# A change to a kernel

A Trainium2 kernel in Tile for eight cores. Each change is traced through the code before it is run; then its result is given, and at the end why.

## The inputs

From the reference program:

~~~python
kernel_name = 'mk_flamingo_gated_d1_seqx_r4_a2100c'
~~~

The reference program's inputs, by name, type and shape, before any split over the cores:

~~~text
x: bfloat16 [32, 128, 512]
ctx_512: bfloat16 [32, 128, 128]
g_xattn: bfloat16 [1]
g_ffn: bfloat16 [1]
L0_ffn_Wr: bfloat16 [512, 7]
L0_ffn_br: bfloat16 [7]
L0_ffn_gate_bias: bfloat16 [7]
L0_ffn_Wup: bfloat16 [7, 512, 512]
L0_ffn_bup: bfloat16 [7, 512]
L0_ffn_Wgate: bfloat16 [7, 512, 512]
L0_ffn_bgate: bfloat16 [7, 512]
L0_ffn_Wdown: bfloat16 [7, 512, 512]
L0_ffn_bdown: bfloat16 [7, 512]
L0_ffn_Wsu: bfloat16 [512, 512]
L0_ffn_bsu: bfloat16 [512]
L0_ffn_Wsg: bfloat16 [512, 512]
L0_ffn_bsg: bfloat16 [512]
L0_ffn_Wsd: bfloat16 [512, 512]
L0_ffn_bsd: bfloat16 [512]
~~~

## The kernel

This version passes the check below. Lines that stand in the diff are not repeated here, as marked.

~~~python
from contextlib import ExitStack
import concourse.bass as bass
import concourse.tile as tile
from concourse import dve_ops, mybir
from concourse.libnrt import PhysicalAddress, logical_to_physical_core_id
from concourse.replica_groups import get_dma_mask_from_physical
F32 = mybir.dt.float32
BF16 = mybir.dt.bfloat16
I32 = mybir.dt.int32
U32 = mybir.dt.uint32
U16 = mybir.dt.uint16
ACTF = mybir.ActivationFunctionType
ALU = mybir.AluOpType
AX = mybir.AxisListType
NB = 4
E = 7
def input_shard_spec():
# ... lines 18 to 39 stand in the diff
    out = outs[0]
    with ExitStack() as st:
        const = st.enter_context(tc.tile_pool(name="const", bufs=1))
        wpool = st.enter_context(tc.tile_pool(name="w", bufs=1))
        small = st.enter_context(tc.tile_pool(name="small", bufs=2))
        psp = st.enter_context(tc.tile_pool(name="psp", bufs=1, space=bass.MemoryType.PSUM))
        work = st.enter_context(tc.tile_pool(name="work", bufs=2))
        def pt(shape, dt, name):
            return psp.tile(shape, dt, name=name, tag="pt", bufs=2)
        def pbig(shape, name):
            return psp.tile(shape, F32, name=name, tag="big", bufs=2)
        def pacc(name):
            return psp.tile([128, 2, 512], F32, name=name, tag="acc", bufs=1)
        call = const.tile([128, NB, 128], BF16, name="call")
        nc.sync.dma_start(out=call[:], in_=ctx[:, :, :].rearrange("b t d -> t b d"))
        xs = []
        for b in range(NB):
            xt = const.tile([128, 512], BF16, name=f"x{b}")
            (nc.scalar if b % 2 == 0 else nc.sync).dma_start(out=xt[:], in_=x[b])
            xs.append(xt)
        gts = const.tile([128, 2], BF16, name="gts")
        rb = const.tile([128, 2, 8], BF16, name="rb")
        nc.gpsimd.memset(rb[:], -1.0e30)
        wr = const.tile([128, 4, 8], BF16, name="wr")
# ... lines 64 to 69 stand in the diff
        nc.sync.dma_start(out=rb[:, 0, 0:E], in_=ins["L0_ffn_br"][:].partition_broadcast(128))
        nc.sync.dma_start(out=rb[:, 1, 0:E], in_=ins["L0_ffn_gate_bias"][:].partition_broadcast(128))
        W = {}
        def load_w(key, ap):
            t = wpool.tile([128, 4, 512], BF16, name=f"w_{key[0]}_{key[1]}")
            nc.sync.dma_start(out=t[:], in_=ap.rearrange("(k p) n -> p k n", p=128))
            W[key] = t
        load_w(("u", 7), ins["L0_ffn_Wsu"][:, :])
        load_w(("g", 7), ins["L0_ffn_Wsg"][:, :])
        load_w(("d", 7), ins["L0_ffn_Wsd"][:, :])
        for e in range(E):
# ... lines 81 to 108 stand in the diff
            nc.gpsimd.memset(t[:], 1.0)
            nc.gpsimd.tensor_copy(t[:, :, 0:16], call[:, b, :].rearrange("p (k d) -> p k d", d=16))
            cp.append(t)
# ... lines 112 to 204 stand in the diff
        posm = [const.tile([128, 2, 8], F32, name=f"posm{g}") for g in range(2)]
# ... lines 206 to 259 stand in the diff
                for k in range(4):
                    nc.tensor.matmul(
# ... lines 262 to 316 stand in the diff
            for eng, nm in ((nc.tensor, "pe"), (nc.scalar, "act"), (nc.vector, "dve")):
                _, (n, n2) = nc.values_load_multi_w_load_instructions(
                    cnts[g][0:1, e, :], engines=[eng.engine], min_val=1, max_val=512,
                    skip_runtime_bounds_check_because=why)
                r = [eng.shape_register((i % 8) * 4 + k) for k in range(3)]
                eng.move_shape(r, [[(1, n)], [(1, n2)], [(1, n), (256, 4)]])
                regs[nm, g, e], regs[nm + "2", g, e], regs[nm + "4", g, e] = r
# ... lines 324 to 329 stand in the diff
                s["x"] = xTs[g]
                return
            load_regs(i, g, e)
            S = work.tile([128, 2, 256], BF16, name="S", bufs=3)
            for t in range(2):
                nc.gpsimd.tensor_scalar(
                    out=S[:, t, :], in0=iota256[:], scalar1=posm[g][:, t, e : e + 1], scalar2=None, op0=ALU.is_equal)
            ps = pt([128, 512], F32, "pst")
            nc.tensor.matmul(
                ps[:, 0:256], lhsT=sel[:, e, :], rhs=wpT[g][:].rearrange("p t c -> p (t c)"), start=True, stop=True)
            for c in range(2):
                for t in range(2):
                    nc.tensor.matmul(
                        ps[:, 256 + c : 257 + c], lhsT=S[:, t, c * 128 : (c + 1) * 128], rhs=wpb[g][:, t, e : e + 1],
                        start=(t == 0), stop=(t == 1))
            ST = work.tile([128, 2, 256], BF16, name="ST", bufs=5)
# ... lines 346 to 351 stand in the diff
            for m in range(4):
                for t in range(2):
                    nc.tensor.matmul(
                        dyn(px[:, m, :], "pe", g, e), lhsT=xns[g][:, t, m * 128 : (m + 1) * 128],
# ... lines 356 to 361 stand in the diff
            for m in range(4):
                for k in range(4):
                    nc.tensor.matmul(
                        dyn(p[:, m, :], "pe", g, e), lhsT=W[kind, e][:, k, m * 128 : (m + 1) * 128],
                        rhs=dyn(src[:, k, :], "pe", g, e), start=(k == 0), stop=(k == 3))
            return p
        def stage_u(i, g, e):
            s = state[i]
            p = ffn_up(i, g, e, "u", s["x"])
            s["u"] = work.tile([128, 4, 256], BF16, name="u", bufs=3)
            for m in range(4):
# ... lines 373 to 378 stand in the diff
            sg = work.tile([128, 4, 256], BF16, name="sg")
            for m in range(4):
# ... lines 381 to 394 stand in the diff
            accs[g] = pacc(f"acc{g}")
            return True
        accs = {}
        def stage_dn(i, g, e):
            s = state[i]
            gg = s["gg"]
            if e == 7:
                st0 = first(g)
                for t in range(2):
                    for k in range(4):
                        nc.tensor.matmul(
                            accs[g][:, t, :], lhsT=gg[:, k, t * 128 : (t + 1) * 128], rhs=W["d", 7][:, k, :],
                            start=st0 and k == 0, stop=False)
                    nc.tensor.matmul(accs[g][:, t, :], lhsT=wpT[g][:, t, :], rhs=bdn[:], start=False, stop=False)
                return
            y = work.tile([128, 2, 512], BF16, name="y", bufs=3)
            for c in range(2):
                py = pt([128, 512], F32, "py")
                for k in range(4):
                    o, w = py[:], W["d", e][:, k, :]
                    if c:
                        o, w = o.shape_from_register(regs["pe2", g, e]), w.shape_from_register(regs["pe2", g, e])
                    nc.tensor.matmul(
                        o, lhsT=gg[:, k, c * 128 : (c + 1) * 128], rhs=w, start=(k == 0), stop=(k == 3))
                if c == 0:
                    nc.scalar.mul(y[:, 0, :], py[:], s["pr"][:, 0:1])
                else:
                    r = regs["act2", g, e]
                    nc.scalar.activation(
                        y[:, 1, :].shape_from_register(r), py[:].shape_from_register(r), ACTF.Identity, scale=s["pr"][:, 1:2])
            s["y"] = y
        def stage_c(i, g, e, last, cc):
            s = state[i]
            if e == 7:
                return
            st0 = first(g)
            for t in range(2):
                for c in range(2):
                    o, w = accs[g][:, t, :], s["y"][:, c, :]
                    if c:
                        o, w = o.shape_from_register(regs["pe2", g, e]), w.shape_from_register(regs["pe2", g, e])
                    nc.tensor.matmul(
                        o, lhsT=s["ST"][:, c, t * 128 : (t + 1) * 128], rhs=w, start=st0 and c == 0,
                        stop=last and c == 1)
                if last:
                    finish_tile(g, t, cc)
        every = nc.dram_tensor("every", [2, 2, 7, 128, 512], BF16)
        o4 = out[:, :, :].rearrange("(r g b) t h -> g b r t h", g=2, b=2)
        ET = mybir.EngineType
        def finish_tile(g, t, cc):
            res = work.tile([128, 512], BF16, name="res")
            nc.vector.scalar_tensor_tensor(
                out=res[:], in0=accs[g][:, t, :], scalar=tg[:, 1:2], in1=x1s[g][:, t, :], op0=ALU.mult, op1=ALU.add)
            ev = every[g, t]
            recv = cc.sems[2 * g + t]
            for arm in tc.SwitchCoreId([ET.Pool, ET.SP], n=256):
                rank = arm.logical % 8
                base = arm.logical - rank
                if rank:
                    phys = logical_to_physical_core_id(base, arm.node_id_4)
                    pa = PhysicalAddress.from_phys(phys, node_id=arm.node_id_4)
                    mask = get_dma_mask_from_physical(arm.pa.phys, phys)
                    cc.remote_dma(
                        ev[rank - 1], res[:], remote_sem=recv, pid=pa.pnc, routing_id=pa.rid, dma_engine_mask=mask)
                else:
                    if g == 0 and t == 0:
                        cc.wait_entry_barrier(synchronizes=[every[:, :, :, :, :]])
                    n = 0
                    for r in range(1, 8):
                        sp = logical_to_physical_core_id(base + r, arm.node_id_4)
                        n += bin(get_dma_mask_from_physical(sp, arm.pa.phys)).count("1")
# ... lines 466 to 489 stand in the diff
            if i < N:
# ... lines 491 to 496 stand in the diff
            if j >= 0:
                g, e = jobs[j]
# ... lines 499 to 519 stand in the diff
~~~

## The check

Each version is built for the chip and then run in the instruction-level simulator with its race detector on. The run must end, and the outputs must be finite and agree with the reference within bounds. A version can fail by a data race, a semaphore race, a deadlock, NaN or inf, wrong values, a read of memory that it has not written, or a refusal by the build. The simulator fills memory that was never written with NaN and refuses most reads of bytes that still belong to an earlier tile. Tile gives a tile its slot at its first write; tiles of one tag take their slots in the order in which the code first writes them, while other ready work may be reordered; a deadlock over slots is found when the kernel is built.

## Change 1, to the kernel above

~~~diff
--- before.py
+++ after.py
@@ -18,22 +18,34 @@
     ax = ("core_a", "core_b", "hbm")
     return {"x": (ax, None, None), "ctx_512": (ax, None, None)}
 KLIM = 200.0
-def rsqrt(nc, pool, var, n, tag):
+def rsqrt(nc, pool, var, n, tag, res):
     v = pool.tile([128, n], F32, name=f"rs_v{tag}")
     y = pool.tile([128, n], F32, name=f"rs_y{tag}")
     t = pool.tile([128, n], F32, name=f"rs_t{tag}")
+    res.append(y)
     nc.vector.tensor_scalar(out=v[:], in0=var, scalar1=1e-5, scalar2=None, op0=ALU.add)
+    yield
     nc.vector.tensor_scalar(
         out=y[:].bitcast(I32), in0=v[:].bitcast(I32), scalar1=1, scalar2=None, op0=ALU.logical_shift_right
     )
+    yield
     nc.vector.tensor_scalar(
         out=y[:].bitcast(I32), in0=y[:].bitcast(I32), scalar1=-1.0, scalar2=float(0x5F3759DF), op0=ALU.mult, op1=ALU.add
     )
     for _ in range(2):
+        yield
         nc.vector.tensor_tensor(out=t[:], in0=y[:], in1=y[:], op=ALU.mult)
+        yield
         nc.vector.scalar_tensor_tensor(out=t[:], in0=t[:], scalar=-0.5, in1=v[:], op0=ALU.mult, op1=ALU.mult)
+        yield
         nc.vector.scalar_tensor_tensor(out=y[:], in0=t[:], scalar=1.5, in1=y[:], op0=ALU.add, op1=ALU.mult)
-    return y
+    yield
+def drain(*gens):
+    gens = list(gens)
+    while gens:
+        for g in list(gens):
+            if next(g, gens) is gens:
+                gens.remove(g)
 def kernel(tc: tile.TileContext, ins: dict, outs: list) -> None:
     nc = tc.nc
     x, ctx = ins["x"], ins["ctx_512"]
@@ -64,6 +76,7 @@
         bst = const.tile([64, 128], BF16, name="bst")
         bdn = const.tile([16, 512], BF16, name="bdn")
         nc.gpsimd.memset(wr[:], 0.0)
+        nc.gpsimd.memset(bdn[:], 0.0)
         nc.sync.dma_start(out=gts[:, 0:1], in_=ins["g_xattn"][:].partition_broadcast(128))
         nc.sync.dma_start(out=gts[:, 1:2], in_=ins["g_ffn"][:].partition_broadcast(128))
         nc.sync.dma_start(out=wr[:, :, 0:E], in_=ins["L0_ffn_Wr"][:, :].rearrange("(k p) e -> p k e", p=128))
@@ -81,28 +94,12 @@
             load_w(("u", e), ins["L0_ffn_Wup"][e])
             load_w(("g", e), ins["L0_ffn_Wgate"][e])
             load_w(("d", e), ins["L0_ffn_Wdown"][e])
-        def iota(shape, pattern, cm, name, dt=F32, base=0):
-            t = const.tile(shape, dt, name=name)
-            nc.gpsimd.iota(t[:], pattern=pattern, base=base, channel_multiplier=cm, allow_small_or_imprecise_dtypes=True)
-            return t
         onesb = const.tile([128, 256], BF16, name="onesb")
         nc.vector.memset(onesb[:], 1.0)
         ident = const.tile([128, 128], BF16, name="ident")
         nc.gpsimd.affine_select(
             out=ident[:], in_=onesb[:, 0:128], pattern=[[-1, 128]], compare_op=ALU.is_equal, fill=0.0, base=0,
             channel_multiplier=1)
-        ksq = work.tile([128, NB * 128], F32, name="ksq", tag="P")
-        nc.scalar.activation(ksq[:], call[:].rearrange("p b d -> p (b d)"), ACTF.Square)
-        kn = const.tile([128, 32], F32, name="kn")
-        nc.vector.tensor_reduce(out=kn[:], in_=ksq[:].rearrange("p (k d) -> p k d", d=16), axis=AX.X, op=ALU.add)
-        kok = const.tile([128, 32], BF16, name="kok")
-        nc.vector.tensor_scalar(out=kok[:], in0=kn[:], scalar1=KLIM, scalar2=None, op0=ALU.is_le)
-        pf = pt([128, 32], F32, "pf")
-        nc.tensor.matmul(pf[:], lhsT=onesb[:, 0:128], rhs=kok[:], start=True, stop=True)
-        kmin = const.tile([128, 1], F32, name="kmin")
-        nc.vector.tensor_reduce(out=kmin[:], in_=pf[:], axis=AX.X, op=ALU.min)
-        kflag = const.tile([128, 1], I32, name="kflag")
-        nc.vector.tensor_scalar(out=kflag[:], in0=kmin[:], scalar1=127.5, scalar2=None, op0=ALU.is_lt)
         xnp, cp, vvs = [], [], []
         for b in range(NB):
             t = const.tile([128, 8, 32], BF16, name=f"cp{b}")
@@ -112,93 +109,24 @@
             t = const.tile([128, 2, 4, 4, 32], BF16, name=f"xnp{b}")
             (nc.vector if b < 2 else nc.gpsimd).memset(t[:], 0.0)
             xnp.append(t)
-        def ln1_stats(bb, pool, tag):
-            mv = pool.tile([128, len(bb), 2], F32, name=f"mv{tag}")
-            for k, b in enumerate(bb):
-                bs = small.tile([128, 6], F32, name="bs")
-                nc.vector.bn_stats(bs[:], xs[b][:])
-                nc.vector.bn_aggr(mv[:, k, :], bs[:])
-            r = rsqrt(nc, pool, mv[:, :, 1], len(bb), tag)
-            return {b: (mv[:, k, 0:1], r[:, k : k + 1]) for k, b in enumerate(bb)}
-        def ln1(b, dst, stats):
-            for s in range(2):
-                nc.vector.tensor_scalar(
-                    out=dst[:, s, :, :, 0:16].rearrange("p g k d -> p k g d"),
-                    in0=xs[b][:, s * 256 : s * 256 + 256].rearrange("p (k g d) -> p k g d", g=4, d=16),
-                    scalar1=stats[b][0], scalar2=stats[b][1], op0=ALU.subtract, op1=ALU.mult,
-                )
-        def qk_transposes(b, xq):
-            kT = work.tile([128, 2, 128], BF16, name="kT", bufs=4)
-            qT = work.tile([128, 2, 4, 128], BF16, name="qT", bufs=4)
-            pk = pt([128, 2, 128], BF16, "pk")
-            for s in range(2):
-                nc.tensor.transpose(pk[:, s, :], cp[b][:, s * 4 : s * 4 + 4, :].rearrange("p k d -> p (k d)"), ident[:])
-            nc.vector.tensor_copy(kT[:], pk[:])
-            pq = pt([128, 2, 4, 128], BF16, "pq")
-            for s in range(2):
-                for g in range(4):
-                    nc.tensor.transpose(pq[:, s, g, :], xq[:, s, g].rearrange("p k d -> p (k d)"), ident[:])
-            nc.vector.tensor_copy(qT[:], pq[:])
-            return kT, qT
-        flag = nc.values_load(
-            kflag[0:1, 0:1], engines=[mybir.EngineType.PE, mybir.EngineType.DVE], min_val=0, max_val=1,
-            skip_runtime_bounds_check_because="a comparison writes 0 or 1")
-        with tc.If(flag > 0):
-            xq = work.tile([128, 2, 4, 4, 32], BF16, name="xq", tag="P")
-            nc.vector.memset(xq[:], 0.0)
-            slow = ln1_stats(range(NB), small, "s")
-            for b in range(NB):
-                ln1(b, xq, slow)
-                kT, qT = qk_transposes(b, xq)
-                for s in range(2):
-                    mneg = small.tile([128, 4, 4], F32, name="mneg")
-                    for j in range(4):
-                        ps = pt([128, 4, 128], F32, "ps")
-                        for g in range(4):
-                            nc.tensor.matmul(
-                                ps[:, g, :], lhsT=qT[32 * j : 32 * j + 16, s, g, :], rhs=kT[32 * j : 32 * j + 16, s, :],
-                                start=True, stop=True)
-                        nc.vector.tensor_reduce(out=mneg[:, :, j], in_=ps[:], axis=AX.X, op=ALU.max)
-                    nc.vector.tensor_scalar(
-                        out=xnp[b][:, s, :, :, 16], in0=mneg[:], scalar1=-1.0, scalar2=None, op0=ALU.mult)
         tg = const.tile([128, 2], F32, name="tg")
-        nc.scalar.activation(tg[:], gts[:], ACTF.Tanh)
         for b in range(NB):
-            t = const.tile([128, 8, 17], BF16, name=f"vv{b}")
-            nc.gpsimd.memset(t[:], 1.0)
+            vvs.append(const.tile([128, 8, 17], BF16, name=f"vv{b}"))
+            nc.gpsimd.memset(vvs[b][:], 1.0)
+        def make_vv(b):
             nc.gpsimd.tensor_scalar(
-                out=t[:, :, 0:16], in0=call[:, b, :].rearrange("p (k d) -> p k d", d=16), scalar1=tg[:, 0:1],
+                out=vvs[b][:, :, 0:16], in0=call[:, b, :].rearrange("p (k d) -> p k d", d=16), scalar1=tg[:, 0:1],
                 scalar2=None, op0=ALU.mult)
-            vvs.append(t)
         nc.scalar.dma_start(out=bst[0:28, :], in_=ins["L0_ffn_bup"][:, :].rearrange("e (k p) -> (e k) p", p=128))
         nc.scalar.dma_start(out=bst[28:32, :], in_=ins["L0_ffn_bsu"][:].rearrange("(k p) -> k p", p=128))
         nc.scalar.dma_start(out=bst[32:60, :], in_=ins["L0_ffn_bgate"][:, :].rearrange("e (k p) -> (e k) p", p=128))
         nc.scalar.dma_start(out=bst[60:64, :], in_=ins["L0_ffn_bsg"][:].rearrange("(k p) -> k p", p=128))
-        nc.gpsimd.memset(bdn[:], 0.0)
         nc.scalar.dma_start(out=bdn[0:7, :], in_=ins["L0_ffn_bdown"][:, :])
         nc.scalar.dma_start(out=bdn[7:8, :], in_=ins["L0_ffn_bsd"][:].rearrange("(o h) -> o h", o=1))
         ub = const.tile([128, 128], BF16, name="ub")
         bT = const.tile([128, 64], F32, name="bT")
-        iota8 = iota([128, 8], [[1, 8]], 0, "iota8")
-        iota256 = iota([128, 256], [[1, 256]], 0, "iota256", BF16)
-        slot = iota([128, 2], [[128, 2]], 1, "slot")
         sel = const.tile([16, E, 128], BF16, name="sel")
         ggs = [const.tile([128, 4, 256], BF16, name=f"gg{i}") for i in range(3)]
-        def moe_constants():
-            nc.gpsimd.affine_select(
-                out=ub[:], in_=onesb[:, 0:128], pattern=[[1, 128]], compare_op=ALU.is_gt, fill=0.0, base=0,
-                channel_multiplier=-1)
-            nc.vector.scalar_tensor_tensor(
-                out=ub[:], in0=ident[:], scalar=-1024.0, in1=ub[:], op0=ALU.mult, op1=ALU.add)
-            pb = pt([128, 64], BF16, "pb")
-            nc.tensor.transpose(pb[:], bst[:], ident[0:64, 0:64])
-            nc.vector.tensor_copy(bT[:], pb[:])
-            nc.gpsimd.memset(sel[:], 1.0)
-            nc.gpsimd.affine_select(
-                out=sel[:], in_=sel[:], pattern=[[-1, E], [0, 128]], compare_op=ALU.is_equal, fill=0.0, base=-8,
-                channel_multiplier=1)
-            for t in ggs:
-                nc.gpsimd.memset(t[:], 0.0)
         x1s = [const.tile([128, 2, 512], F32, name=f"x1_{g}") for g in range(2)]
         xns = [const.tile([128, 2, 512], BF16, name=f"xn_{g}") for g in range(2)]
         xTs = [const.tile([128, 4, 256], BF16, name=f"xT{g}") for g in range(2)]
@@ -206,54 +134,144 @@
         wpb = [const.tile([128, 2, 16], BF16, name=f"wpb{g}") for g in range(2)]
         wpT = [const.tile([16, 2, 128], BF16, name=f"wpT{g}") for g in range(2)]
         cnts = [const.tile([128, 8, 2], I32, name=f"cnt{g}") for g in range(2)]
-        Ps = {}
-        def scores(b):
-            kT, qT = qks[b]
-            Ps[b] = P = work.tile([128, 8, 512], BF16, name="P", tag="P")
+        dummy = const.tile([128, 1], F32, name="dummy")
+        iota8 = const.tile([128, 8], I32, name="iota8")
+        iota256 = const.tile([128, 256], BF16, name="iota256")
+        slot = const.tile([128, 2], F32, name="slot")
+        def pool_constants():
+            for t, pat, cm in ((iota8, [[1, 8]], 0), (iota256, [[1, 256]], 0), (slot, [[128, 2]], 1)):
+                nc.gpsimd.iota(t[:], pattern=pat, base=0, channel_multiplier=cm, allow_small_or_imprecise_dtypes=True)
+            nc.gpsimd.affine_select(
+                out=ub[:], in_=onesb[:, 0:128], pattern=[[1, 128]], compare_op=ALU.is_gt, fill=0.0, base=0,
+                channel_multiplier=-1)
+            nc.gpsimd.affine_select(
+                out=ub[:], in_=ub[:], pattern=[[1, 128]], compare_op=ALU.not_equal, fill=-1024.0, base=0,
+                channel_multiplier=-1)
+            for g in range(2):
+                nc.gpsimd.memset(wpb[g][:, :, 7:8], 1.0)
+            nc.gpsimd.memset(sel[:], 1.0)
+            nc.gpsimd.affine_select(
+                out=sel[:], in_=sel[:], pattern=[[-1, E], [0, 128]], compare_op=ALU.is_equal, fill=0.0, base=-8,
+                channel_multiplier=1)
+            for t in ggs:
+                nc.gpsimd.memset(t[:], 0.0)
+        mvs = {}
+        rs = {}
+        def bn(b, pool, tag=""):
+            bs = small.tile([128, 6], F32, name="bs", bufs=4)
+            nc.vector.bn_stats(bs[:], xs[b][:])
+            return bs
+        def aggr(b, bs, mv):
+            nc.vector.bn_aggr(mv[:, b % mv.shape[1], :], bs[:])
+        def ln1(b, dst, mv, r, ss=(0, 1)):
+            k = b % mv.shape[1]
+            for s in ss:
+                nc.vector.tensor_scalar(
+                    out=dst[:, s, :, :, 0:16].rearrange("p g k d -> p k g d"),
+                    in0=xs[b][:, s * 256 : s * 256 + 256].rearrange("p (k g d) -> p k g d", g=4, d=16),
+                    scalar1=mv[:, k, 0:1], scalar2=r[:, k : k + 1], op0=ALU.subtract, op1=ALU.mult,
+                )
+        kTs = [const.tile([128, 2, 128], BF16, name=f"kT{b}") for b in range(NB)]
+        qTs = [const.tile([128, 2, 4, 128], BF16, name=f"qT{b}") for b in range(NB)]
+        def k_pe(b):
+            pk = pt([128, 2, 128], BF16, "pk")
             for s in range(2):
-                for jp in range(2):
-                    sc = pbig([128, 2, 512], "sc")
-                    for jj in range(2):
-                        j = jp * 2 + jj
-                        nc.tensor.matmul(
-                            sc[:, jj, :], lhsT=kT[32 * j : 32 * j + 17, s, :],
-                            rhs=qT[32 * j : 32 * j + 17, s].rearrange("p g t -> p (g t)"), start=True, stop=True,
-                        )
-                    k0 = s * 4 + jp * 2
-                    nc.scalar.activation(P[:, k0 : k0 + 2, :], sc[:], ACTF.Exp, scale=0.25)
+                nc.tensor.transpose(pk[:, s, :], cp[b][:, s * 4 : s * 4 + 4, :].rearrange("p k d -> p (k d)"), ident[:])
+            return pk
+        def q_pe(b, xq):
+            pq = pt([128, 2, 4, 128], BF16, "pq")
+            for s in range(2):
+                for g in range(4):
+                    nc.tensor.transpose(pq[:, s, g, :], xq[:, s, g].rearrange("p k d -> p (k d)"), ident[:])
+            return pq
+        def slow_maxima():
+            xq = work.tile([128, 2, 4, 4, 32], BF16, name="xq", tag="P")
+            nc.vector.memset(xq[:], 0.0)
+            mv = small.tile([128, NB, 2], F32, name="mvs")
+            for b in range(NB):
+                aggr(b, bn(b, small), mv)
+            r = []
+            drain(rsqrt(nc, small, mv[:, :, 1], NB, "s", r))
+            for b in range(NB):
+                ln1(b, xq, mv, r[0])
+                pk = k_pe(b)
+                nc.vector.tensor_copy(kTs[b][:], pk[:])
+                pq = q_pe(b, xq)
+                nc.vector.tensor_copy(qTs[b][:], pq[:])
+                for s in range(2):
+                    mneg = small.tile([128, 4, 4], F32, name="mneg")
+                    for j in range(4):
+                        ps = pt([128, 4, 128], F32, "ps")
+                        for g in range(4):
+                            nc.tensor.matmul(
+                                ps[:, g, :], lhsT=qTs[b][32 * j : 32 * j + 16, s, g, :],
+                                rhs=kTs[b][32 * j : 32 * j + 16, s, :], start=True, stop=True)
+                        nc.vector.tensor_reduce(out=mneg[:, :, j], in_=ps[:], axis=AX.X, op=ALU.max)
+                    nc.vector.tensor_scalar(
+                        out=xnp[b][:, s, :, :, 16], in0=mneg[:], scalar1=-1.0, scalar2=None, op0=ALU.mult)
+        Ps = [None] * NB
+        def score(b, q):
+            s, jp = q // 2, q % 2
+            if q == 0:
+                Ps[b] = work.tile([128, 8, 512], BF16, name="P", tag="P")
+            sc = pbig([128, 2, 512], "sc")
+            for jj in range(2):
+                j = jp * 2 + jj
+                nc.tensor.matmul(
+                    sc[:, jj, :], lhsT=kTs[b][32 * j : 32 * j + 17, s, :],
+                    rhs=qTs[b][32 * j : 32 * j + 17, s].rearrange("p g t -> p (g t)"), start=True, stop=True,
+                )
+            k0 = s * 4 + jp * 2
+            nc.scalar.activation(Ps[b][:, k0 : k0 + 2, :], sc[:], ACTF.Exp, scale=0.25)
+        pos_ = {}
         def values(b):
-            P = Ps[b]
-            pa = pacc("po") if b < 2 else pbig([128, 2, 512], "po")
-            po = pa[:, :, 0:272].rearrange("p f (h d) -> p f h d", d=17)
+            pa = pacc("po")
+            pos_[b] = po = pa[:, :, 0:272].rearrange("p f (h d) -> p f h d", d=17)
             for k in range(8):
                 for g in range(4):
                     nc.tensor.matmul(
-                        po[:, k // 4, (k % 4) * 4 + g, :], lhsT=P[:, k, g * 128 : (g + 1) * 128],
+                        po[:, k // 4, (k % 4) * 4 + g, :], lhsT=Ps[b][:, k, g * 128 : (g + 1) * 128],
                         rhs=vvs[b][:, k, :], start=True, stop=True,
                     )
+        aos = {}
+        def g_norm(b):
+            po = pos_[b]
             rec = small.tile([128, 2, 16], F32, name="rec")
             nc.vector.reciprocal(rec[:], po[:, :, :, 16])
-            ao = work.tile([128, 512], F32, name="ao")
+            yield
+            aos[b] = ao = work.tile([128, 512], F32, name="ao")
             nc.vector.tensor_tensor(
                 out=ao[:].rearrange("p (f h d) -> p f h d", f=2, d=16),
                 in0=po[:, :, :, 0:16], in1=rec[:].unsqueeze(3).to_broadcast([128, 2, 16, 16]), op=ALU.mult,
             )
-            (nc.vector if b == 1 else nc.gpsimd).tensor_tensor(out=x1s[b // 2][:, b % 2, :], in0=ao[:], in1=xs[b][:], op=ALU.add)
-        def ln2(b):
+            yield
+        def g_ln2(b, lag=0):
             g, t = b // 2, b % 2
             x1, xT, xn2 = x1s[g][:, t, :], xTs[g], xns[g][:, t, :]
+            (nc.gpsimd if b > 1 else nc.vector).tensor_tensor(out=x1, in0=aos[b][:], in1=xs[b][:], op=ALU.add)
+            for _ in range(1 + lag):
+                yield
             mv2 = small.tile([128, 2], F32, name="mv2")
             bs2 = small.tile([128, 6], F32, name="bs2")
             nc.vector.bn_stats(bs2[:], x1)
+            yield
             nc.vector.bn_aggr(mv2[:], bs2[:])
-            rs2 = rsqrt(nc, small, mv2[:, 1:2], 1, "b")
+            yield
+            r = []
+            yield from rsqrt(nc, small, mv2[:, 1:2], 1, "b", r)
             nc.vector.tensor_scalar(
-                out=xn2, in0=x1, scalar1=mv2[:, 0:1], scalar2=rs2[:], op0=ALU.subtract, op1=ALU.mult)
+                out=xn2, in0=x1, scalar1=mv2[:, 0:1], scalar2=r[0][:], op0=ALU.subtract, op1=ALU.mult)
+            for _ in range(1 + lag):
+                yield
             px = pt([128, 4, 128], BF16, "px")
             for k in range(4):
                 nc.tensor.transpose(px[:, k, :], xn2[:, k * 128 : (k + 1) * 128], ident[:])
+            for _ in range(1 + lag):
+                yield
             nc.vector.tensor_copy(xT[:, :, t * 128 : (t + 1) * 128], px[:])
-        def router(g):
+            for _ in range(1 + lag):
+                yield
+        def g_router(g, lag=0):
             xT = xTs[g]
             pg = pt([128, 2, 8], F32, "pg")
             for t in range(2):
@@ -262,55 +280,79 @@
                         pg[:, t, :], lhsT=xT[:, k, t * 128 : (t + 1) * 128], rhs=wr[:, k, :],
                         start=(k == 0), stop=(k == 3),
                     )
+            for _ in range(1 + lag):
+                yield
             gate = small.tile([128, 2, 8], F32, name="gate")
             bg = small.tile([128, 2, 8], F32, name="bg")
             nc.vector.tensor_tensor(
                 out=gate[:], in0=pg[:], in1=rb[:, 0:1, :].to_broadcast([128, 2, 8]), op=ALU.add)
+            yield
             nc.vector.tensor_tensor(
                 out=bg[:], in0=gate[:], in1=rb[:, 1:2, :].to_broadcast([128, 2, 8]), op=ALU.add)
+            yield
             mx = small.tile([128, 2, 8], F32, name="mx")
             mi = small.tile([128, 2, 8], U32, name="mi")
             for t in range(2):
-                nc.vector.max_with_indices(mx[:, t, :], mi[:, t, :], bg[:, t, :])
-            mif = small.tile([128, 2, 2], F32, name="mif")
-            nc.vector.tensor_copy(mif[:], mi[:, :, 0:2])
+                nc.vector.max(out=mx[:, t, :], in_=bg[:, t, :])
+            yield
+            for t in range(2):
+                nc.vector.max_index(out=mi[:, t, :], in_max=mx[:, t, :], in_values=bg[:, t, :])
+            yield
             oh = small.tile([128, 2, 2, 8], F32, name="oh")
             nc.vector.tensor_tensor(
-                out=oh[:].rearrange("p t i e -> p (t i) e"), in0=iota8[:].unsqueeze(1).to_broadcast([128, 4, 8]),
-                in1=mif[:].rearrange("p t i -> p (t i)").unsqueeze(2).to_broadcast([128, 4, 8]), op=ALU.is_equal,
+                out=oh[:], in0=iota8[:].unsqueeze(1).unsqueeze(1).to_broadcast([128, 2, 2, 8]),
+                in1=mi[:, :, 0:2].bitcast(I32).unsqueeze(3).to_broadcast([128, 2, 2, 8]), op=ALU.is_equal,
             )
+            yield
             M = small.tile([128, 2, 8], BF16, name="M")
             nc.vector.tensor_tensor(out=M[:], in0=oh[:, :, 0, :], in1=oh[:, :, 1, :], op=ALU.add)
+            Mh = small.tile([128, 2, 8], F32, name="Mh")
+            yield
+            nc.vector.tensor_scalar(out=Mh[:], in0=M[:], scalar1=0.5, scalar2=None, op0=ALU.mult)
+            for _ in range(lag):
+                yield
             pp = pt([128, 3, 8], F32, "pp")
-            nc.tensor.matmul(pp[:, 2, :], lhsT=onesb[:, 0:128], rhs=M[:, 0, :], start=True, stop=False)
-            nc.tensor.matmul(pp[:, 2, :], lhsT=onesb[:, 0:128], rhs=M[:, 1, :], start=False, stop=True)
             nc.tensor.matmul(pp[:, 0, :], lhsT=ub[:], rhs=M[:, 0, :], start=True, stop=True)
             nc.tensor.matmul(pp[:, 1, :], lhsT=ub[:], rhs=M[:, 1, :], start=True, stop=False)
             nc.tensor.matmul(pp[:, 1, :], lhsT=onesb[:, 0:128], rhs=M[:, 0, :], start=False, stop=True)
-            big = small.tile([128, 8], F32, name="bigc")
-            nc.vector.tensor_scalar(out=cnts[g][:, :, 0], in0=pp[:, 2, :], scalar1=1.0, scalar2=None, op0=ALU.max)
-            nc.vector.tensor_scalar(
-                out=big[:], in0=pp[:, 2, :], scalar1=128.5, scalar2=511.0, op0=ALU.is_gt, op1=ALU.mult)
-            nc.vector.tensor_scalar(out=cnts[g][:, :, 1], in0=big[:], scalar1=1.0, scalar2=None, op0=ALU.add)
-            nc.vector.tensor_scalar(out=posm[g][:], in0=pp[:, 0:2, :], scalar1=1024.0, scalar2=None, op0=ALU.add)
-            nc.vector.tensor_copy(wpb[g][:, :, 8:16], posm[g][:])
-            Mh = small.tile([128, 2, 8], F32, name="Mh")
-            nc.vector.tensor_scalar(out=Mh[:], in0=M[:], scalar1=0.5, scalar2=None, op0=ALU.mult)
+            nc.tensor.matmul(pp[:, 2, :], lhsT=onesb[:, 0:128], rhs=M[:, 0, :], start=True, stop=False)
+            nc.tensor.matmul(pp[:, 2, :], lhsT=onesb[:, 0:128], rhs=M[:, 1, :], start=False, stop=True)
+            yield
             mg = small.tile([128, 2, 8], F32, name="mg")
             nc.vector.tensor_tensor(out=mg[:], in0=Mh[:], in1=gate[:], op=ALU.mult)
+            yield
             gs = small.tile([128, 2], F32, name="gs")
             nc.vector.tensor_reduce(out=gs[:], in_=mg[:], axis=AX.X, op=ALU.add)
+            for _ in range(1 + lag):
+                yield
+            nc.vector.tensor_scalar(out=posm[g][:], in0=pp[:, 0:2, :], scalar1=1024.0, scalar2=None, op0=ALU.add)
             z = small.tile([128, 2, 8], F32, name="z")
             nc.vector.tensor_tensor(
                 out=z[:], in0=gate[:], in1=gs[:].unsqueeze(2).to_broadcast([128, 2, 8]), op=ALU.subtract)
+            for _ in range(lag):
+                yield
             nc.scalar.activation(z[:], z[:], ACTF.Tanh)
+            yield
+            nc.vector.tensor_scalar(
+                out=wpb[g][:, :, 8:16], in0=pp[:, 0:2, :], scalar1=1024.0, scalar2=None, op0=ALU.add)
+            nc.vector.tensor_scalar(out=cnts[g][:, :, 0], in0=pp[:, 2, :], scalar1=1.0, scalar2=None, op0=ALU.max)
+            bigc = small.tile([128, 8], F32, name="bigc")
+            nc.vector.tensor_scalar(
+                out=bigc[:], in0=pp[:, 2, :], scalar1=128.5, scalar2=511.0, op0=ALU.is_gt, op1=ALU.mult)
+            for _ in range(1 + lag):
+                yield
+            nc.vector.tensor_scalar(out=cnts[g][:, :, 1], in0=bigc[:], scalar1=1.0, scalar2=None, op0=ALU.add)
             nc.vector.scalar_tensor_tensor(
-                out=wpb[g][:, :, 0:8], in0=z[:], scalar=1.0, in1=Mh[:], op0=ALU.add, op1=ALU.mult)
-            nc.vector.memset(wpb[g][:, :, 7:8], 1.0)
+                out=wpb[g][:, :, 0:7], in0=z[:, :, 0:7], scalar=1.0, in1=Mh[:, :, 0:7], op0=ALU.add, op1=ALU.mult)
+            for _ in range(1 + lag):
+                yield
             pw = pt([16, 2, 128], BF16, "pw")
             for t in range(2):
                 nc.tensor.transpose(pw[:, t, :], wpb[g][:, t, :], ident[:])
+            for _ in range(1 + lag):
+                yield
             nc.vector.tensor_copy(wpT[g][:], pw[:])
+            yield
         regs = {}
         def load_regs(i, g, e):
             why = "a count of 256 tokens, at least 1, and one of two constants"
@@ -324,6 +366,11 @@
         def dyn(ap, key, g, e):
             return ap if e == 7 else ap.shape_from_register(regs[key, g, e])
         state = {}
+        background = []
+        def bg(n=1):
+            for _ in range(n):
+                if background and next(background[0], background) is background:
+                    background.pop(0)
         def stage_d(i, g, e):
             s = state[i] = {}
             if e == 7:
@@ -346,6 +393,7 @@
             for c in range(2):
                 nc.vector.tensor_scalar(
                     out=ST[:, c, :], in0=ps[:, 0:256], scalar1=slot[:, c : c + 1], scalar2=None, op0=ALU.is_equal)
+                bg()
             pr = small.tile([128, 2], F32, name="pr", bufs=6)
             nc.vector.tensor_copy(pr[:], ps[:, 256:258])
             px = pbig([128, 4, 256], "pxg")
@@ -356,6 +404,7 @@
                         rhs=dyn(S[:, t, :], "pe", g, e), start=(t == 0), stop=(t == 1))
             xg = work.tile([128, 4, 256], BF16, name="xg", bufs=3)
             nc.vector.tensor_copy(dyn(xg[:], "dve4", g, e), dyn(px[:], "dve4", g, e))
+            bg()
             s["x"], s["ST"], s["pr"] = xg, ST, pr
         def ffn_up(i, g, e, kind, src):
             p = pbig([128, 4, 256], "p" + kind)
@@ -373,6 +422,7 @@
                 nc.vector.tensor_scalar(
                     out=dyn(s["u"][:, m, :], "dve", g, e), in0=dyn(p[:, m, :], "dve", g, e),
                     scalar1=bT[:, e * 4 + m : e * 4 + m + 1], scalar2=None, op0=ALU.add)
+                bg()
         def stage_g(i, g, e):
             s = state[i]
             p = ffn_up(i, g, e, "g", s["u"])
@@ -381,14 +431,19 @@
                 nc.scalar.activation(
                     dyn(sg[:, m, :], "act", g, e), dyn(p[:, m, :], "act", g, e), ACTF.Silu,
                     bias=bT[:, 32 + e * 4 + m : 33 + e * 4 + m])
+            s["sg"] = sg
+        def stage_m(i, g, e):
+            s = state[i]
+            sg = s["sg"]
             s["gg"] = gg = ggs[i % 3]
-            if e == 7:
-                nc.vector.tensor_tensor(out=gg[:], in0=sg[:], in1=s["u"][:], op=ALU.mult)
-            else:
-                for m in range(4):
+            for m in range(4):
+                if e == 7:
+                    nc.vector.tensor_tensor(out=gg[:, m, :], in0=sg[:, m, :], in1=s["u"][:, m, :], op=ALU.mult)
+                else:
                     nc.vector.custom_op(
                         dve_ops.TENSOR_TENSOR_REDUCE, out=dyn(gg[:, m, :], "dve", g, e),
                         in0=dyn(sg[:, m, :], "dve", g, e), in1=dyn(s["u"][:, m, :], "dve", g, e), s0=0.0, s1=1.0)
+                bg()
         def first(g):
             if g in accs:
                 return False
@@ -466,24 +521,6 @@
                     nc.sync.dma_start(out=o4[g, t, 0], in_=res[:])
                     cc.wait_inc(recv, n, acquire=[ev])
                     nc.sync.dma_start(out=o4[g, t, 1:8], in_=ev)
-        qks = {}
-        stats = {}
-        def qk(bb):
-            stats.update(ln1_stats(bb, const, f"a{bb[0]}"))
-            for b in bb:
-                ln1(b, xnp[b], stats)
-                qks[b] = qk_transposes(b, xnp[b])
-        qk((0, 1))
-        scores(0)
-        scores(1)
-        for b in range(2):
-            values(b)
-            ln2(b)
-        qk((2, 3))
-        scores(2)
-        moe_constants()
-        router(0)
-        scores(3)
         jobs = [(0, 7)] + [(0, e) for e in range(E)] + [(1, 0), (1, 7)] + [(1, e) for e in range(1, E)]
         N = len(jobs)
         def step(i):
@@ -491,6 +528,8 @@
                 stage_g(i, *jobs[i])
             if i - 1 < N:
                 stage_dn(i - 1, *jobs[i - 1])
+            if i < N:
+                stage_m(i, *jobs[i])
             if i + 1 < N:
                 stage_u(i + 1, *jobs[i + 1])
             j = i - 2
@@ -499,21 +538,126 @@
                 stage_c(j, g, e, j + 1 == N or jobs[j + 1][0] != g, cc)
             if i + 2 < N:
                 stage_d(i + 2, *jobs[i + 2])
+        def attention_phase():
+            nc.scalar.activation(dummy[:], onesb[:, 0:1], ACTF.Exp)
+            mvA = const.tile([128, 2, 2], F32, name="mvA")
+            mvB = const.tile([128, 2, 2], F32, name="mvB")
+            ksq = work.tile([128, NB * 128], F32, name="ksq", tag="P")
+            nc.scalar.activation(ksq[:], call[:].rearrange("p b d -> p (b d)"), ACTF.Square)
+            nc.scalar.activation(tg[:], gts[:], ACTF.Tanh)
+            bs0 = bn(0, small)
+            kn = const.tile([128, 32], F32, name="kn")
+            nc.vector.tensor_reduce(out=kn[:], in_=ksq[:].rearrange("p (k d) -> p k d", d=16), axis=AX.X, op=ALU.add)
+            aggr(0, bs0, mvA)
+            kok = const.tile([128, 32], BF16, name="kok")
+            nc.vector.tensor_scalar(out=kok[:], in0=kn[:], scalar1=KLIM, scalar2=None, op0=ALU.is_le)
+            bs1 = bn(1, small)
+            pf = pt([128, 32], F32, "pf")
+            nc.tensor.matmul(pf[:], lhsT=onesb[:, 0:128], rhs=kok[:], start=True, stop=True)
+            kmin = const.tile([128, 1], F32, name="kmin")
+            nc.vector.tensor_reduce(out=kmin[:], in_=pf[:], axis=AX.X, op=ALU.min)
+            aggr(1, bs1, mvA)
+            kflag = const.tile([128, 1], I32, name="kflag")
+            nc.vector.tensor_scalar(out=kflag[:], in0=kmin[:], scalar1=127.5, scalar2=None, op0=ALU.is_lt)
+            flag = nc.values_load(
+                kflag[0:1, 0:1], engines=[ET.PE, ET.DVE], min_val=0, max_val=1,
+                skip_runtime_bounds_check_because="a comparison writes 0 or 1")
+            with tc.If(flag > 0):
+                slow_maxima()
+            for b in range(NB):
+                make_vv(b)
+            pool_constants()
+            rA, rB = [], []
+            pk0, pk1 = k_pe(0), k_pe(1)
+            def g_kT():
+                nc.vector.tensor_copy(kTs[0][:], pk0[:])
+                yield
+                yield
+                nc.vector.tensor_copy(kTs[1][:], pk1[:])
+            drain(rsqrt(nc, const, mvA[:, :, 1], 2, "A", rA), g_kT())
+            ln1(0, xnp[0], mvA, rA[0])
+            pq0 = q_pe(0, xnp[0])
+            ln1(1, xnp[1], mvA, rA[0])
+            nc.vector.tensor_copy(qTs[0][:, 0], pq0[:, 0])
+            score(0, 0)
+            score(0, 1)
+            nc.vector.tensor_copy(qTs[0][:, 1], pq0[:, 1])
+            pq1 = q_pe(1, xnp[1])
+            bs2 = bn(2, small)
+            score(0, 2)
+            score(0, 3)
+            nc.vector.tensor_copy(qTs[1][:], pq1[:])
+            bs3 = bn(3, small)
+            aggr(2, bs2, mvB)
+            aggr(3, bs3, mvB)
+            pk2, pk3 = k_pe(2), k_pe(3)
+            def g_kT2():
+                yield
+                nc.vector.tensor_copy(kTs[2][:], pk2[:])
+                yield
+                yield
+                nc.vector.tensor_copy(kTs[3][:], pk3[:])
+            score(1, 0)
+            drain(rsqrt(nc, const, mvB[:, :, 1], 2, "B", rB), g_kT2())
+            ln1(2, xnp[2], mvB, rB[0])
+            pq2 = q_pe(2, xnp[2])
+            ln1(3, xnp[3], mvB, rB[0])
+            nc.vector.tensor_copy(qTs[2][:], pq2[:])
+            score(1, 1)
+            values(0)
+            pq3 = q_pe(3, xnp[3])
+            nc.vector.tensor_copy(qTs[3][:], pq3[:])
+            drain(g_norm(0))
+            score(1, 2)
+            score(1, 3)
+            pb = pt([128, 64], BF16, "pb")
+            nc.tensor.transpose(pb[:], bst[:], ident[0:64, 0:64])
+            l0 = g_ln2(0)
+            for _ in range(4):
+                next(l0)
+            nc.vector.tensor_copy(bT[:], pb[:])
+            score(2, 0)
+            score(2, 1)
+            values(1)
+            def b1():
+                yield from g_norm(1)
+                yield from g_ln2(1)
+            drain(b1(), l0)
+            score(2, 2)
+            score(2, 3)
+            score(3, 0)
+            score(3, 1)
         with tc.collective(
             replica_groups=[list(range(8))], shared_outs=[every[:, :, :, :, :]], sems=4
         ) as cc:
             with tc.manual_schedule(engines={ET.PE, ET.Activation, ET.DVE}):
+                attention_phase()
+                values(2)
+                r0 = g_router(0)
+                next(r0)
+                score(3, 2)
+                score(3, 3)
+                nc.scalar.activation(dummy[:], onesb[:, 0:1], ACTF.Silu)
+                def b2():
+                    yield from g_norm(2)
+                    values(3)
+                    yield from g_ln2(2)
+                def b3():
+                    yield from g_norm(3)
+                    yield from g_ln2(3, 3)
+                    yield from g_router(1, 4)
+                b2_ = b2()
+                for _ in range(3):
+                    next(b2_)
                 stage_d(0, *jobs[0])
+                drain(r0)
+                background.append(b2_)
+                background.append(b3())
                 stage_u(0, *jobs[0])
                 stage_g(0, *jobs[0])
                 stage_d(1, *jobs[1])
+                stage_m(0, *jobs[0])
                 stage_u(1, *jobs[1])
                 stage_d(2, *jobs[2])
-                step(1)
-            for b in range(2, NB):
-                values(b)
-                ln2(b)
-            router(1)
-            with tc.manual_schedule(engines={ET.PE, ET.Activation, ET.DVE}):
-                for i in range(2, N + 2):
+                for i in range(1, N + 2):
                     step(i)
~~~

### Trace

1. Hunks in order.
 - `rsqrt` becomes a generator; `drain` is added.
 - The memset of `bdn` moves up.
 - The attention prologue moves into functions. `kTs`/`qTs` become const tiles. `values(b)` always uses `pacc` (tag acc, 1 buffer, 2 banks).
 - `iota8` becomes I32 and `ub` is built on Pool.
 - `ln2` and `router` become generators `g_ln2` and `g_router` with a `lag`.
 - `background` and `bg()` are added, with calls in `stage_d`, `stage_u` and the new `stage_m`.
 - The tail is reordered under one `manual_schedule`.

2. `rsqrt`. Its yields are one after `v`, one after the shift, three per loop trip for two trips, and one final: 2 + 6 + 1 = 9. The caller reads `r[0]` only after `yield from` or `drain`, so `y` is complete in code order. Two live users of tag `b` (`drain(b1(), l0)`) fit `small` with `bufs=2`. Closed.

3. Pool constants. `ub` gets 1 above the diagonal, 0 elsewhere, then -1024 where `not_equal` fails, on the diagonal. That equals the former `ident * -1024 + ub`. `wpb[g][:, :, 7:8]` is set to 1.0 once; the router then writes `8:16` and `0:7`, so all 16 columns have a writer. `iota8` is I32 against `mi[:, :, 0:2].bitcast(I32)`: small integers compared in fp32, exact. Closed.

4. PSUM budget. pt takes 2 banks, big 2 × 2, acc 2: 8 of 8, as the Trainium skill's PSUM page gives eight 2 KiB banks. SBUF: four `kT` and four `qT` leave `work` and enter `const` at the same size, so growth is small.

5. Tag pt through `attention_phase`. Writes run pf, pk0, pk1, pq0, pq1, pk2, pk3, pq2, pq3, pb, px(0), px(1), then pg. Is each tile two places back already read? pk0 and pk1 are copied inside the `drain` before `q_pe(0, ...)`. The second half of pq0 is copied before pq1, and pq1 before pk2. pk2 and pk3 are copied inside the second drain before pq2. pb is copied after four `next(l0)`, ahead of px. Closed for this phase.

6. Tag P. `score(2, 0)` needs one of two slots; `values(0)` has read `Ps[0]`. `score(3, 0)` follows `values(1)`. Closed.

7. Tag acc. `values(1)` follows `drain(g_norm(0))`; `values(2)` follows `b1()`; `values(3)` follows `g_norm(2)` inside `b2`. Does `g_norm(3)` come before `pacc("acc0")` in `stage_dn(0)`? This needs a count of `bg()` calls.
 Three `next(b2_)` reach the add in `g_ln2(2)`. The remaining `b2` calls are: bn_stats 1, bn_aggr 2, rsqrt 3 to 11, xn2 12, transposes 13, copy 14, exhaustion and pop 15.
 Before `step(1)` the calls are `stage_u(0)` 4, `stage_d(1)` 3, `stage_m(0)` 4, `stage_u(1)` 4, `stage_d(2)` 3, totalling 18. `stage_d(0)` is e == 7 and returns early. `g_norm(3)` occupies calls 16 and 17, before `stage_dn(0)`. Closed.

8. Does the rest of `b3` finish before group 1 is used? Its calls, numbered from its own start:
 - `g_norm(3)`: 1 and 2.
 - `g_ln2(3, 3)`: add 3 (waits to 6), bn_stats 7, bn_aggr 8, rsqrt 9 to 17, xn2 18 (to 21), transposes 22 (to 25), copy of `xT` 26 (to 29).
 - `g_router(1, 4)`: pg 30 (to 34), gate 35, bg 36, max 37, max_index 38, oh 39, M 40, Mh 41 (to 44), pp 45, mg 46, gs 47 (to 51), posm and z 52 (to 55), Tanh 56, wpb 8:16, first count and bigc 57 (to 61), second count and wpb 0:7 62 (to 66), pw transposes 67 (to 71), `nc.vector.tensor_copy(wpT[g][:], pw[:])` 72.
 So `wpT[1]` is written at `b3` call 72, overall call 15 + 72 = 87.

9. First consumer. `jobs` has `(0, 7)` at index 0, `(0, 0..6)` at 1 to 7, and `(1, 0)` at index 8. `stage_d(i + 2, ...)` reaches index 8 in `step(6)`.
 A step makes 4 calls in `stage_m`, 4 in `stage_u` and 3 in `stage_d`. `stage_g`, `stage_dn` and `stage_c` make none. Steps 1 to 5 prepare jobs 3 to 7, none with e == 7, so they add 55: 18 + 55 = 73. In `step(6)`, `stage_m(6)` and `stage_u(7)` bring 81. Entry to `stage_d(8)` is therefore at overall call 81, `b3` call 66.

10. State at `b3` call 66. `cnts[1]` is complete (62), so `load_regs` is served. `posm[1]` (52) serves `S`, and `wpb[1]` (62) serves the weight matmuls. `pw` and `wpT[1]` are not yet emitted. `stage_d(8)` then issues
 `ps[:, 0:256], lhsT=sel[:, e, :], rhs=wpT[g][:].rearrange("p t c -> p (t c)")`
 with g = 1. The `bg()` calls of `stage_d` come later, after `ps`. Could another line write `wpT[1]` earlier? The tile is const, no memset touches it, and `g_router(0)` writes only `wpT[0]`. Could a flush of `background` exist in the unprinted lines? `background` is a new name, and every added line is in the diff: only `bg()` advances it, and nothing drains it.

11. Can dependency tracking repair this? Dependencies follow traced accesses: the read precedes the write in code, so the later write is made to wait on the read, not the reverse. PE order is also kept by the manual schedule. The matmul reads 16 partitions of a tile without any writer so far; no slot has been given by a first write either. The miss is six calls short, the same in every run.

12. Recheck of the count at the tight places. The loop in `rsqrt` leaves its final `yield` after the second trip, giving `xn2` its own call (18). The yields after `Mh` are `range(lag)`, 4, not 5; likewise after `z`. Both were counted as 4. Even if the pop of `b2` cost no call, `b3` would stand at 67, with `pw` written and `wpT[1]` still missing. The finding holds with margin.

13. Remaining places. Across lags one background pt tile stays live while `py` or `pst` cycle through the other slot. With slots drawn from a free pool that works; at most two are live, since `pp` is fully read (57) before `pw` (67). `tc.If` now sits inside the manual schedule; the printed lines show no rule against it.

14. Weighing. Certain on every schedule: the `wpT[1]` read in `stage_d(8)` precedes its only write. NaN would follow in `ST`'s comparison input, but the unwritten read is met first. The forecast is a failure by reading memory not yet written.

Verdict before the run: it reads memory that it has not written, or goes out of bounds (chance of passing: 5 in 100).

### Result

The version read memory that it had not written, or went out of bounds.

~~~text
concourse.bass_interp.WorkerFailure: Worker process crashed during simulation: 1 (exit code 1), 2 (exit code 1), 3 (exit code 1), 4 (exit code 1), 5 (exit code 1), 6 (exit code 1), 7 (exit code 1), 8 (exit code 1)
Worker 1 raised RuntimeError: Attempt to read data for sbuf tensor wpT1_236 (id: 72) accessed memory that's uninitialized
(The other workers' errors are in this exception's `raised`, and on stderr.)
~~~

## Trying a fix

Steps 8 to 10 found it: the message's `wpT1` is `wpT[1]`, read by `stage_d(8)` after 66 calls of `b3`, while `g_router(1, 4)` writes it at call 72. Seven waits precede that write, so lag 2 removes 14 calls and writes it at 58.

~~~diff
--- before.py
+++ after.py
@@ -646,5 +646,5 @@
                     yield from g_norm(3)
                     yield from g_ln2(3, 3)
-                    yield from g_router(1, 4)
+                    yield from g_router(1, 2)
                 b2_ = b2()
                 for _ in range(3):
~~~

`cnts[1]`, `posm[1]`, `wpb[1]` and `wpT[1]` are all written before `stage_d(8)`, with eight calls to spare. No space is added. The moved waits shift where `pp` and `pw` take a `pt` slot, but one background tile beside `ps` or `py` is still at most two live. `acc` is untouched, as `g_norm(3)` keeps its place. What remains is a fault in group 1 that the early stop hid. Chance of passing: 90 in 100.

The patched version passed the check.

The run confirms that lag 2 puts the copy into `wpT[1]` before `stage_d(8)` reads it, and no fault of group 1 showed behind the first. The spare of eight calls comes from the count, and the patched version was not run on a chip. It cures the fault and gives up 14 waits between `g_router(1, 2)` and its results. The order still rests on counting: no printed line drains `background` before group 1.

## Why change 1 failed

Deciding rule, from the code: a write made in a generator is emitted only when a call that advances the generator reaches it, for `b3` a `bg()` call, so it has to be reached before the line that reads the tile. Before the change `router(1)` stood ahead of `for i in range(2, N + 2)`, so every group 1 job came after it. A chip would be harmed: by the code, PE multiplies whatever those bytes hold, and `ST` is built from the result.

The trace in hindsight. Steps 8 to 10 decided it, and their counts hold.

Step 5 is incomplete to the point of being false: "Writes run pf, pk0, pk1". Between `pf` and `pk0` the code also writes the tiles of `slow_maxima()`: one `pk`, one `pq` and eight `ps` for each of four b, 40 in all. The forecast does not hang on it.

Step 11's "no slot has been given by a first write either" follows the check's rule on slots, but it led to no refusal: the build finished, and the simulator named the tensor. Step 13 cites no printed rule for the free pool or for `tc.If`, but its conclusions held: a deadlock over slots is found at the build, and the build finished.

To carry over. When straight-line work becomes a generator advanced a call at a time by other stages, count the calls up to the first consumer of each tile it writes, or look for a line that drains it before that consumer.
